# A change to a kernel

A Trainium2 kernel in Tile for eight cores. Each change is traced through the code before it is run; then its result is given, and at the end why.

## The inputs

From the reference program:

~~~python
kernel_name = 'mk_adaln_d1_jaxref_r8_046fdc'
~~~

The reference program's inputs, by name, type and shape, before any split over the cores:

~~~text
L0_attn_hidden_states: bfloat16 [2, 512, 512]
L0_attn_w_qa: bfloat16 [512, 192]
L0_attn_g_qa: bfloat16 [192]
L0_attn_w_qb: bfloat16 [192, 6144]
L0_attn_w_kva: bfloat16 [512, 128]
L0_attn_g_kva: bfloat16 [64]
L0_attn_w_kvb: bfloat16 [64, 8192]
L0_attn_w_o: bfloat16 [4096, 512]
L0_ffn_lora_A: bfloat16 [8, 16, 512]
L0_ffn_lora_B: bfloat16 [8, 512, 16]
L0_ffn_W: bfloat16 [512, 512]
L0_ffn_bias: bfloat16 [512]
L0_ffn_lora_weights: bfloat16 [8]
L0_c: bfloat16 [2, 512]
L0_wmod: bfloat16 [512, 3072]
~~~

## The kernel

This version passes the check below.

~~~python
import numpy as np
import ml_dtypes
import concourse.bass as bass
import concourse.tile as tile
from concourse import mybir
from concourse.libnrt import (
    TRN2_NUM_CORES_PER_NODE,
    PhysicalAddress,
    get_dma_mask_from_physical,
    logical_to_physical_core_id,
)
BF = mybir.dt.bfloat16
F32 = mybir.dt.float32
AF = mybir.ActivationFunctionType
ALU = mybir.AluOpType
NODE = TRN2_NUM_CORES_PER_NODE
QK = 192
LN_EPS = 1e-5
RMS_EPS = 1e-6
def input_shard_spec():
    heads = ("core_b", "hbm")
    return {
        "L0_attn_hidden_states": ("core_a", heads, None),
        "L0_attn_w_qb": (None, heads),
        "L0_attn_w_kvb": (None, heads),
        "L0_attn_w_o": (heads, None),
        "L0_c": ("core_a", None),
    }
def _rope_tables():
    inv = 1.0 / 10000.0 ** (np.arange(0, 64, 2, dtype=np.float32) / 64.0)
    freqs = np.outer(np.arange(512, dtype=np.float32), inv).astype(np.float32)
    emb = np.concatenate([freqs, freqs], -1)
    cos = np.cos(emb)
    sin = np.sin(emb)
    sin[:, :32] *= -1.0
    return cos, sin
def _q_tables():
    cos, sin = _rope_tables()
    c2 = np.concatenate([cos.T, cos.T], 0)
    s2 = np.concatenate([sin.T, sin.T], 0)
    return np.concatenate([c2, s2], 1).astype(ml_dtypes.bfloat16)
def _k_tables():
    cos, sin = _rope_tables()
    return np.concatenate([cos, sin], 1).astype(np.float32)
def _bits(mask):
    return [e for e in range(16) if mask >> e & 1]
def _spread(src, dsts, per):
    taken, out = 0, []
    for d in dsts:
        mine = [e for e in _bits(get_dma_mask_from_physical(src, d)) if not taken >> e & 1][:per]
        assert len(mine) == per
        m = sum(1 << e for e in mine)
        taken |= m
        out.append(m)
    return out
def _chip(arm):
    base = arm.logical - arm.logical % 8
    phys = [logical_to_physical_core_id(lg % NODE, arm.node_id_4 & 1, trn_type="TRN2")
            for lg in range(base, base + 8)]
    return arm.logical % 8, phys
def _send(arm, phys, to, mask, src, dst, sem):
    return bass.RemoteDMATransfer(
        dma_engine_mask=mask, srcs=[src],
        dsts=[bass.Dst(dst, rid=arm.pa.rid, pnc=PhysicalAddress.from_phys(phys[to]).pnc, write_sem=sem)],
        alu_op=bass.HOSTGEN_ALU_COPY)
def kernel(tc, ins, outs):
    from contextlib import ExitStack
    with ExitStack() as st:
        _kernel(st, tc, ins, outs)
def _kernel(st, tc, ins, outs):
    nc = tc.nc
    ET = mybir.EngineType
    x_d = ins["L0_attn_hidden_states"]
    c_d = ins["L0_c"]
    wmod_d = ins["L0_wmod"]
    wqa_d = ins["L0_attn_w_qa"]
    wkva_d = ins["L0_attn_w_kva"]
    gqa_d = ins["L0_attn_g_qa"]
    gkva_d = ins["L0_attn_g_kva"]
    wqb_d = ins["L0_attn_w_qb"]
    wkvb_d = ins["L0_attn_w_kvb"]
    wo_d = ins["L0_attn_w_o"]
    la_d = ins["L0_ffn_lora_A"]
    lb_d = ins["L0_ffn_lora_B"]
    fw_d = ins["L0_ffn_W"]
    fb_d = ins["L0_ffn_bias"]
    lw_d = ins["L0_ffn_lora_weights"]
    out_d = outs[0]
    qt_const = nc.inline_tensor(_q_tables(), name="qtab")
    kt_const = nc.inline_tensor(_k_tables(), name="ktab")
    sb = st.enter_context(tc.sbuf_pool(name="sb", bufs=1))
    psS = st.enter_context(tc.psum_pool(name="psS", bufs=2))
    psA = st.enter_context(tc.psum_pool(name="psA", bufs=2))
    psO = st.enter_context(tc.psum_pool(name="psO", bufs=2))
    def T(shape, dt, name):
        return sb.tile(shape, dt, name=name)
    def PS(dt=F32):
        return psS.tile([128, 1024 if dt == F32 else 2048], dt, name="ps_s", tag="s")
    def PA(dt=F32):
        return psA.tile([128, 512 if dt == F32 else 1024], dt, name="ps_a", tag="a")
    def PO(dt=F32):
        return psO.tile([128, 512 if dt == F32 else 1024], dt, name="ps_o", tag="o")
    x = T([128, 512], BF, "x")
    cT = T([128, 4], BF, "cT")
    wmC = T([128, 4, 512], BF, "wmC")
    wmS = T([128, 4, 512], BF, "wmS")
    wmG = T([128, 4, 512], BF, "wmG")
    wmB = T([128, 4, 1536], BF, "wmB")
    wqa = T([128, 4, 192], BF, "wqa")
    wkva = T([128, 4, 128], BF, "wkva")
    wqb = T([96, 2, 8, 192], BF, "wqb")
    wkvb = T([128, 4, 256], BF, "wkvb")
    wo = T([128, 8, 512], BF, "wo")
    qtab = T([128, 2, 512], BF, "qtab")
    ktab = T([128, 128], F32, "ktab")
    gq_b = T([128, 192], BF, "gq_b")
    gk_b = T([128, 64], BF, "gk_b")
    lA = T([128, 512], BF, "lA")
    lB = [T([128, 8, 16], BF, "lB%d" % i) for i in range(4)]
    fW = T([128, 4, 512], BF, "fW")
    coef = T([128, 1], BF, "coef")
    fb = T([1, 512], BF, "fb")
    snd = T([128, 584], BF, "snd")
    kv = T([128, 4, 584], BF, "kv")
    recv = [T([128, 4, 256], BF, "recv%d" % i) for i in range(2)]
    fin = [T([128, 8, 256], BF, "fin%d" % i) for i in range(2)]
    part = [T([128, 4, 2, 128], BF, "part%d" % i) for i in range(2)]
    res = [T([128, 256], BF, "res%d" % i) for i in range(2)]
    cc = st.enter_context(tc.collective(
        replica_groups=[list(range(8))],
        shared_outs=[kv[:], recv[0][:], recv[1][:], fin[0][:], fin[1][:]], sems=5))
    st.enter_context(tc.manual_schedule(engines={ET.PE, ET.Activation, ET.DVE, ET.Pool, ET.SP}))
    nc.scalar.preload_act_table_set("natural_log_exp_and_others")
    nc.scalar.dma_start(out=cT[:], in_=c_d[0, :].rearrange("(p j) -> p j", p=128))
    wm_v = wmod_d[:, :].rearrange("(p j) f -> p j f", p=128)
    nc.sync.dma_start(out=x[:], in_=x_d[0, :, :])
    nc.sync.dma_start(out=wmS[:], in_=wm_v[:, :, 0:512])
    nc.sync.dma_start(out=wmC[:], in_=wm_v[:, :, 512:1024])
    nc.sync.dma_start(out=wqa[:], in_=wqa_d[:, :].rearrange("(p j) f -> p j f", p=128))
    nc.sync.dma_start(out=wkva[:], in_=wkva_d[:, :].rearrange("(p j) f -> p j f", p=128))
    nc.sync.dma_start(out=wqb[:], in_=wqb_d[:, :].rearrange("(k p) (h c) -> p k h c", p=96, h=8))
    for e in range(2):
        nc.sync.dma_start(out=wkvb[64 * e:64 * e + 64, :, :],
                          in_=wkvb_d[:, :].rearrange("l (r e c) -> e l r c", r=4, e=2)[e])
    nc.sync.dma_start(out=qtab[:], in_=qt_const[:, :].rearrange("p (a t) -> p a t", a=2))
    ident_t = T([128, 128], BF, "ident")
    ident = ident_t[:]
    ones = T([128, 128], BF, "ones")
    nc.vector.memset(ones[:], 1.0)
    nc.gpsimd.affine_select(out=ident, in_=ones[:], pattern=[[-1, 128]], base=0, channel_multiplier=1,
                            compare_op=ALU.is_equal, fill=0.0)
    pid = nc.gpsimd.partition_id()
    nc.gpsimd.dma_start(out=ktab[:], in_=kt_const[bass.ds((pid % 4) * 128, 128), :])
    nc.gpsimd.dma_start(out=gq_b[:], in_=gqa_d[:].partition_broadcast(128))
    nc.gpsimd.dma_start(out=gk_b[:], in_=gkva_d[:].partition_broadcast(128))
    nc.gpsimd.dma_start(out=coef[:], in_=lw_d[:].unsqueeze(1).to_broadcast([8, 16]))
    eps = T([128, 2], F32, "eps")
    nc.vector.memset(eps[:, 0:1], LN_EPS)
    nc.vector.memset(eps[:, 1:2], 1e-18)
    nc.vector.memset(snd[:], 1.0)
    meanm = T([128, 128], BF, "meanm")
    nc.vector.memset(meanm[:], 1.0 / 512)
    sig = T([128, 4], F32, "sig")
    siluT = T([128, 4], BF, "siluT")
    nc.scalar.activation(sig[:], cT[:], AF.Exp, scale=-1.0)
    nc.vector.tensor_scalar(sig[:], sig[:], 1.0, None, ALU.add)
    nc.vector.reciprocal(sig[:], sig[:])
    nc.vector.tensor_tensor(siluT[:], cT[:], sig[:], ALU.mult)
    def h4(ap):
        return ap.rearrange("p (h q) -> p q h", q=4)
    def modcols(ps, n, w):
        for kc in range(4):
            for j in range(4):
                nc.tensor.matmul(ps[:, n + kc:n + kc + 1], lhsT=w(j, kc), rhs=siluT[:, j:j + 1],
                                 start=(j == 0), stop=(j == 3))
    def lnstats(src, tag):
        s6 = T([128, 6], F32, "s6" + tag)
        mv = T([128, 2], F32, "mv" + tag)
        rs = T([128, 1], F32, "rs" + tag)
        nc.vector.bn_stats(s6[:], src)
        nc.vector.bn_aggr(mv[:], s6[:])
        nc.scalar.activation(rs[:], mv[:, 1:2], AF.Ln, bias=eps[:, 0:1])
        nc.scalar.activation(rs[:], rs[:], AF.Exp, scale=-0.5)
        return mv, rs
    mv, rs = lnstats(x[:], "1")
    xn = T([128, 512], BF, "xn")
    xnT = T([128, 4, 128], BF, "xnT")
    hT = T([128, 4, 128], BF, "hT")
    nc.vector.tensor_scalar(xn[:], x[:], mv[:, 0:1], rs[:, 0:1], ALU.subtract, ALU.mult)
    xps = PO(BF)
    for j in range(4):
        nc.tensor.transpose(xps[:, j * 128:(j + 1) * 128], h4(xn[:])[:, j, :], ident)
    nc.scalar.copy(xnT[:], xps[:, 0:512].rearrange("p (j t) -> p j t", j=4))
    ms = PO()
    modcols(ms, 0, lambda j, kc: h4(wmS[:, j, :])[:, kc, :])
    sa = T([128, 4], F32, "sa")
    ca1 = T([128, 4], F32, "ca1")
    nc.vector.tensor_copy(sa[:], ms[:, 0:4])
    mc = PA()
    modcols(mc, 0, lambda j, kc: h4(wmC[:, j, :])[:, kc, :])
    nc.vector.tensor_scalar(ca1[:], mc[:, 0:4], 1.0, None, ALU.add)
    for j in range(4):
        nc.vector.tensor_scalar(hT[:, j, :], xnT[:, j, :], ca1[:, j:j + 1], sa[:, j:j + 1], ALU.mult, ALU.add)
    z = PS()
    for j in range(4):
        nc.tensor.matmul(z[:, 0:192], lhsT=hT[:, j, :], rhs=wqa[:, j, :], start=(j == 0), stop=(j == 3))
    for j in range(4):
        nc.tensor.matmul(z[:, 192:256], lhsT=hT[:, j, :], rhs=wkva[:, j, 0:64], start=(j == 0), stop=(j == 3))
    z2 = PA()
    for j in range(4):
        nc.tensor.matmul(z2[:, 0:64], lhsT=hT[:, j, :], rhs=wkva[:, j, 64:128], start=(j == 0), stop=(j == 3))
    zq, zk, zr = z[:, 0:192], z[:, 192:256], z2[:, 0:64]
    ssq = T([128, 2], F32, "ssq")
    junk = T([128, 256], BF, "junk")
    rinv = T([128, 2], F32, "rinv")
    kin = T([128, 192], BF, "kin")
    qc = T([128, 192], BF, "qc")
    kr1 = T([128, 64], F32, "kr1")
    kr2 = T([128, 64], F32, "kr2")
    nc.scalar.activation(junk[:, 0:192], zq, AF.Square, scale=192.0 ** -0.5, accum_out=ssq[:, 0:1])
    nc.scalar.activation(junk[:, 192:256], zk, AF.Square, scale=64.0 ** -0.5, accum_out=ssq[:, 1:2])
    nc.vector.tensor_tensor(kr1[:], zr, ktab[:, 0:64], ALU.mult)
    nc.vector.tensor_tensor(kr2[:, 0:32], zr[:, 32:64], ktab[:, 64:96], ALU.mult)
    nc.vector.tensor_tensor(kr2[:, 32:64], zr[:, 0:32], ktab[:, 96:128], ALU.mult)
    nc.vector.tensor_tensor(kin[:, 64:128], kr1[:], kr2[:], ALU.add)
    nc.scalar.activation(rinv[:], ssq[:], AF.Ln, bias=eps[:, 1:2])
    nc.scalar.activation(rinv[:], rinv[:], AF.Exp, scale=0.5)
    nc.vector.tensor_scalar(rinv[:], rinv[:], RMS_EPS, None, ALU.add)
    nc.vector.reciprocal(rinv[:], rinv[:])
    nc.vector.scalar_tensor_tensor(
        kin[:].rearrange("p (a c) -> p a c", a=3)[:, 0:3:2, :], zk.unsqueeze(1).to_broadcast([128, 2, 64]),
        rinv[:, 1:2], gk_b[:].unsqueeze(1).to_broadcast([128, 2, 64]), ALU.mult, ALU.mult)
    nc.vector.scalar_tensor_tensor(qc[:], zq, rinv[:, 0:1], gq_b[:], ALU.mult, ALU.mult)
    wqT = T([128, 8, 2, 96], BF, "wqT")
    wkT = T([128, 8, 64], BF, "wkT")
    wvT = T([128, 8, 64], BF, "wvT")
    WA = T([96, 2, 8, 64], BF, "WA")
    WR = T([96, 2, 8, 64], BF, "WR")
    WB = T([96, 2, 8, 64], BF, "WB")
    for k in range(2):
        nc.gpsimd.tensor_copy(WR[:, k, :, :], wqb[:, k, :, 128:192])
        nc.gpsimd.tensor_copy(WB[:, k, :, 0:32], wqb[:, k, :, 160:192])
        nc.gpsimd.tensor_copy(WB[:, k, :, 32:64], wqb[:, k, :, 128:160])
    nc.gpsimd.tensor_copy(snd[:, 512:576], kin[:, 0:64])
    def wq_half(half):
        ps = PS(BF)
        pv = ps[:, 0:768].rearrange("p (h k c) -> p h k c", h=4, k=2)
        for h in range(4):
            for k in range(2):
                nc.tensor.transpose(pv[:, h, k, :], wqb[:, k, 4 * half + h, 0:128], ident[0:96, 0:96])
        return pv
    pv0 = wq_half(0)
    tk = PO(BF)
    for e in range(2):
        nc.tensor.transpose(tk[:, e * 128:e * 128 + 128], kin[:, 64 - 64 * e:192 - 64 * e], ident)
    tq = PO(BF)
    for k in range(2):
        nc.tensor.transpose(tq[0:96, k * 128:(k + 1) * 128], qc[:, k * 96:(k + 1) * 96], ident)
    nc.scalar.copy(snd[:, 256:512], tk[:, 0:256])
    nc.vector.tensor_copy(snd[0:96, 0:256], tq[0:96, 0:256])
    for arm in tc.SwitchCoreId([ET.Pool], n=4 * NODE):
        rank, phys = _chip(arm)
        b0 = rank - rank % 4
        masks = _spread(phys[rank], phys[b0:b0 + 4], 4)
        cc.remote_dma_fused([_send(arm, phys, b0 + j, masks[j], snd[:], kv[:, rank % 4, :], cc.sems[0].sem)
                             for j in range(4)])
    cc.wait_inc(cc.sems[0], 16, acquire=[kv[:]])
    nc.gpsimd.memset(wo[0:1, 0, 0:2], 0.0)
    nc.sync.dma_start(out=wo[:], in_=wo_d[:, :].rearrange("(h p) f -> p h f", p=128))
    nc.sync.dma_start(out=wmG[:], in_=wm_v[:, :, 1024:1536])
    nc.sync.dma_start(out=wmB[:], in_=wm_v[:, :, 1536:3072])
    nc.sync.dma_start(out=fb[:], in_=fb_d[:].unsqueeze(0))
    nc.sync.dma_start(out=fW[:], in_=fw_d[:, :].rearrange("(c p) f -> p c f", p=128))
    for oc in range(4):
        nc.sync.dma_start(out=lB[oc][:], in_=lb_d[:, oc * 128:(oc + 1) * 128, :].rearrange("n p r -> p n r"))
    nc.sync.dma_start(out=lA[:], in_=la_d[:, :, :].rearrange("n r f -> (n r) f"))
    nc.vector.tensor_copy(wqT[:, 0:4, :, :], pv0)
    pv1 = wq_half(1)
    ps = PO(BF)
    for r in range(4):
        nc.tensor.transpose(ps[:, r * 128:(r + 1) * 128], wkvb[:, r, 0:128], ident)
    nc.scalar.copy(wqT[:, 4:8, :, :], pv1)
    nc.vector.tensor_copy(wkT[:], ps[:, 0:512].rearrange("p (h l) -> p h l", h=8))
    mps = PS()
    for k in range(2):
        for h in range(8):
            nc.tensor.matmul(mps[0:96, k * 512 + (h ^ 1) * 64:k * 512 + (h ^ 1) * 64 + 64],
                             lhsT=wqT[:, h, k, :], rhs=wkT[:, h, :], start=True, stop=True)
    for k, cp in ((0, nc.vector.tensor_copy), (1, nc.scalar.copy)):
        cp(WA[:, k, :, :], mps[0:96, k * 512:(k + 1) * 512].rearrange("p (h c) -> p h c", h=8))
    ps = PO(BF)
    for r in range(4):
        nc.tensor.transpose(ps[:, r * 128:(r + 1) * 128], wkvb[:, r, 128:256], ident)
    nc.vector.tensor_copy(wvT[:], ps[:, 0:512].rearrange("p (h l) -> p h l", h=8))
    Q = T([128, 8, 512], BF, "Q")
    O = T([128, 4, 8, 64], BF, "O")
    OT = T([128, 4, 512], BF, "OT")
    L = T([128, 8, 4], F32, "L")
    Wvo = T([128, 4, 512], BF, "Wvo")
    ga = T([128, 4], F32, "ga")
    Ps = {}
    def qcT(k):
        return kv[0:96, :, k * 128:(k + 1) * 128]
    def KT(h, kt):
        return kv[:, kt, 256 + 128 * (h % 2):384 + 128 * (h % 2)]
    def qproj(r):
        t1 = sb.tile([128, 512], BF, name="t1", tag="t1", bufs=2)
        t2 = sb.tile([128, 512], BF, name="t2", tag="t2", bufs=2)
        a, rr, b = PA(), PA(), PO()
        for dst, w in ((rr, WR), (b, WB), (a, WA)):
            for k in range(2):
                nc.tensor.matmul(dst[:], lhsT=w[:, k, 2 * r:2 * r + 2, :].rearrange("p h c -> p (h c)"), rhs=qcT(k),
                                 start=(k == 0), stop=(k == 1))
        nc.vector.tensor_tensor(t1[:], rr[:], qtab[:, 0, :], ALU.mult)
        nc.vector.tensor_tensor(t2[:], b[:], qtab[:, 1, :], ALU.mult)
        nc.scalar.copy(Q[64:128, 2 * r, :], a[64:128, :])
        nc.scalar.copy(Q[0:64, 2 * r + 1, :], a[0:64, :])
        nc.vector.tensor_tensor(Q[0:64, 2 * r, :], t1[0:64, :], t2[0:64, :], ALU.add)
        nc.vector.tensor_tensor(Q[64:128, 2 * r + 1, :], t1[64:128, :], t2[64:128, :], ALU.add)
    def S(h):
        P = sb.tile([128, 4, 512], BF, name="P", tag="P", bufs=3)
        Ps[h] = P
        for half in range(2):
            s = PS()
            for i in range(2):
                kt = 2 * half + i
                nc.tensor.matmul(s[:, i * 512:(i + 1) * 512], lhsT=KT(h, kt), rhs=Q[:, h, :],
                                 start=True, stop=True)
            nc.scalar.activation(P[:, 2 * half:2 * half + 2, :], s[:].rearrange("p (k t) -> p k t", k=2),
                                 AF.Exp, scale=QK ** -0.5)
    def PV(h):
        P = Ps.pop(h)
        o = PO()
        ov = o[:, 0:260].rearrange("p (q f) -> p q f", q=4)
        for qt in range(4):
            for kt in range(4):
                nc.tensor.matmul(ov[:, qt, :], lhsT=P[:, kt, qt * 128:(qt + 1) * 128],
                                 rhs=kv[:, kt, 512:577], start=(kt == 0), stop=(kt == 3))
        nc.vector.reciprocal(L[:, h, :], ov[:, :, 64])
        nc.vector.tensor_tensor(O[:, :, h, :], ov[:, :, 0:64],
                                L[:, h, :].unsqueeze(2).to_broadcast([128, 4, 64]), ALU.mult)
    def otrans(r):
        ps = PO(BF)
        for qt in range(4):
            nc.tensor.transpose(ps[:, qt * 128:(qt + 1) * 128],
                                O[:, qt, 2 * r:2 * r + 2, :].rearrange("p e l -> p (e l)"), ident)
        nc.vector.tensor_copy(OT[:, r, :], ps[:, 0:512])
    def wvo(r):
        ps = PO()
        for e in range(2):
            nc.tensor.matmul(ps[64 * e:64 * e + 64, :], lhsT=wvT[:, 2 * r + e, :], rhs=wo[:, 2 * r + e, :],
                             start=True, stop=True)
        nc.vector.tensor_copy(Wvo[:, r, :], ps[:])
    def gatecol(src, dst, tag):
        sg = T([128, 4], F32, "sg" + tag)
        mg = T([128, 4], F32, "mg" + tag)
        nc.vector.tensor_scalar(sg[:], src, 0.0, 0.5, ALU.is_ge, ALU.subtract)
        nc.scalar.activation(mg[:], src, AF.Abs, scale=2.0)
        nc.vector.scalar_tensor_tensor(dst, mg[:], 0.5, sg[:], ALU.max, ALU.mult)
    def acc(ps, hc, rs):
        for r in rs:
            nc.tensor.matmul(ps[:, 0:512], lhsT=h4(Wvo[:, r, :])[:, hc, :], rhs=OT[:, r, :],
                             start=(r == 0), stop=(r == 3))
    def evac(ps, hc):
        dst = part[hc // 2][:, :, hc % 2, :]
        src = ps[:, 0:512].rearrange("p (j t) -> p j t", j=4)
        if hc % 2 == 0:
            nc.scalar.mul(dst, src, ga[:, hc:hc + 1])
        else:
            nc.vector.tensor_scalar(dst, src, ga[:, hc:hc + 1], None, ALU.mult)
    mods = T([128, 12], F32, "mods")
    cb1 = T([128, 4], F32, "cb1")
    gb = T([128, 4], F32, "gb")
    fbc = T([128, 4], F32, "fbc")
    sbrep = T([128, 4, 128], BF, "sbrep")
    fbrep = T([128, 4, 128], BF, "fbrep")
    dg = T([128, 4, 128], BF, "dg")
    BT = T([128, 512], BF, "BT")
    W2u = T([128, 4, 512], BF, "W2u")
    W2c = T([128, 4, 512], BF, "W2c")
    W2 = T([128, 4, 512], BF, "W2")
    coef2 = T([128, 1], F32, "coef2")
    def mod_ga():
        g = PO()
        modcols(g, 0, lambda j, kc: h4(wmG[:, j, :])[:, kc, :])
        gatecol(g[:, 0:4], ga[:], "a")
    def mod_b():
        m = PO()
        modcols(m, 0, lambda j, kc: h4(wmB[:, j, 0:512])[:, kc, :])
        modcols(m, 4, lambda j, kc: h4(wmB[:, j, 512:1024])[:, kc, :])
        modcols(m, 8, lambda j, kc: wmB[:, j, 1024 + kc * 128:1152 + kc * 128])
        for oc in range(4):
            nc.tensor.matmul(m[:, 12 + oc:13 + oc], lhsT=fb[0:1, oc * 128:(oc + 1) * 128], rhs=ones[0:1, 0:1],
                             start=True, stop=True)
        nc.vector.tensor_copy(mods[:], m[:, 0:12])
        nc.vector.tensor_copy(fbc[:], m[:, 12:16])
        nc.vector.tensor_scalar(cb1[:], mods[:, 4:8], 1.0, None, ALU.add)
        gatecol(mods[:, 8:12], gb[:], "b")
        nc.vector.tensor_scalar(coef2[:], coef[:], 2.0, None, ALU.mult)
        for oc in range(4):
            nc.gpsimd.tensor_scalar(dg[:, oc, :], ident, gb[:, oc:oc + 1], None, ALU.mult)
        nc.gpsimd.tensor_copy(sbrep[:], mods[:, 0:4].unsqueeze(2).to_broadcast([128, 4, 128]))
        nc.gpsimd.tensor_copy(fbrep[:], fbc[:].unsqueeze(2).to_broadcast([128, 4, 128]))
    def w_bt():
        ps = PO()
        for oc in range(4):
            nc.tensor.matmul(ps[:, oc * 128:(oc + 1) * 128], lhsT=lB[oc][:].rearrange("p n r -> p (n r)"),
                             rhs=dg[:, oc, :], start=True, stop=True)
        nc.vector.tensor_scalar(BT[:], ps[:], coef2[:, 0:1], None, ALU.mult)
    def w_eff(kc):
        ps = PO()
        nc.tensor.matmul(ps[:], lhsT=h4(lA[:])[:, kc, :], rhs=BT[:], start=True, stop=False)
        for oc in range(4):
            nc.tensor.matmul(ps[:, oc * 128:(oc + 1) * 128], lhsT=h4(fW[:, oc, :])[:, kc, :],
                             rhs=dg[:, oc, :], start=False, stop=(oc == 3))
        nc.vector.tensor_copy(W2u[:, kc, :], ps[:])
        nc.gpsimd.tensor_scalar(W2c[:, kc, :], W2u[:, kc, :], cb1[:, kc:kc + 1], None, ALU.mult)
    def w_center():
        ps = PO()
        for kc in range(4):
            nc.tensor.matmul(ps[:], lhsT=meanm[:], rhs=W2c[:, kc, :], start=(kc == 0), stop=(kc == 3))
        for kc in range(4):
            nc.vector.tensor_tensor(W2[:, kc, :], W2c[:, kc, :], ps[:], ALU.subtract)
    qproj(0)
    qproj(1)
    S(0)
    S(1)
    PV(0)
    qproj(2)
    S(2)
    PV(1)
    otrans(0)
    wvo(0)
    S(3)
    PV(2)
    qproj(3)
    S(4)
    PV(3)
    otrans(1)
    wvo(1)
    mod_ga()
    S(5)
    PV(4)
    wvo(2)
    mod_b()
    S(6)
    PV(5)
    otrans(2)
    wvo(3)
    w_bt()
    w_eff(0)
    S(7)
    w_eff(1)
    PV(6)
    a01 = [PA(), PA()]
    for hc in range(2):
        acc(a01[hc], hc, range(3))
    PV(7)
    LO, HI = 1e-30, 1e30
    lc = T([128, 32], F32, "lc")
    bad = T([128, 32], BF, "bad")
    flag = T([1, 1], mybir.dt.int32, "flag")
    Lf = L[:].rearrange("p h q -> p (h q)")
    nc.vector.tensor_scalar(lc[:], Lf, LO, HI, ALU.max, ALU.min)
    nc.vector.tensor_tensor(bad[:], lc[:], Lf, ALU.not_equal)
    a23 = [PS(), PS()]
    for hc in range(2):
        acc(a23[hc], 2 + hc, range(3))
    otrans(3)
    bps = PO()
    nc.tensor.matmul(bps[0:1, 0:32], lhsT=ones[:, 0:1], rhs=bad[:], start=True, stop=True)
    nc.vector.tensor_reduce(flag[:], bps[0:1, 0:32], mybir.AxisListType.X, ALU.max)
    for hc in range(4):
        p = (a01 + a23)[hc]
        acc(p, hc, [3])
        evac(p, hc)
    redo = nc.values_load(flag[0:1, 0:1], engines=[ET.PE, ET.Activation, ET.DVE, ET.Pool, ET.SP],
                          min_val=0, max_val=128)
    Pf = T([128, 512], BF, "Pf")
    PfT = T([128, 4, 128], BF, "PfT")
    nmx = T([128, 1], F32, "nmx")
    li = T([128, 1], F32, "li")
    with tc.If(redo != 0, preferred_fallthrough_block=False):
        with tc.For_i(0, 4, 1, hint_engines=()) as r:
            with tc.For_i(0, 4, 1, hint_engines=()) as qt:
                for e in range(2):
                    s = PS()
                    off = 256 + 128 * e
                    nc.tensor.matmul(s[:, 0:512],
                                     lhsT=Q[:].rearrange("p h t -> p (h t)")[:, bass.ds(r * 1024 + qt * 128 + e * 512, 128)],
                                     rhs=kv[:, :, off:off + 128], start=True, stop=True)
                    nc.vector.tensor_reduce(nmx[:], s[:, 0:512], mybir.AxisListType.X, ALU.max)
                    nc.vector.tensor_scalar(nmx[:], nmx[:], -QK ** -0.5, None, ALU.mult)
                    nc.scalar.activation(Pf[:], s[:, 0:512], AF.Exp, scale=QK ** -0.5, bias=nmx[:, 0:1])
                    tp = PO(BF)
                    for kt in range(4):
                        nc.tensor.transpose(tp[:, kt * 128:(kt + 1) * 128], Pf[:, kt * 128:(kt + 1) * 128], ident)
                    nc.vector.tensor_copy(PfT[:], tp[:, 0:512].rearrange("p (k q) -> p k q", k=4))
                    o = PO()
                    for kt in range(4):
                        nc.tensor.matmul(o[:, 0:65], lhsT=PfT[:, kt, :], rhs=kv[:, kt, 512:577],
                                         start=(kt == 0), stop=(kt == 3))
                    nc.vector.reciprocal(li[:], o[:, 64:65])
                    nc.vector.tensor_scalar(
                        O[:].rearrange("p q h l -> p (q h l)")[:, bass.ds(qt * 512 + r * 128 + e * 64, 64)],
                        o[:, 0:64], li[:, 0:1], None, ALU.mult)
        for r in range(4):
            otrans(r)
        for hc in range(4):
            p = PS()
            acc(p, hc, range(4))
            evac(p, hc)
    for half in range(2):
        for arm in tc.SwitchCoreId([ET.Pool], n=4 * NODE):
            rank, phys = _chip(arm)
            b0 = rank - rank % 4
            masks = _spread(phys[rank], phys[b0:b0 + 4], 4)
            cc.remote_dma_fused([_send(arm, phys, b0 + j, masks[j], part[half][:, j, :, :],
                                       recv[half][:, rank % 4, :], cc.sems[1 + half].sem)
                                 for j in range(4)])
    w_eff(2)
    w_eff(3)
    w_center()
    x2v = PO()
    for kc in range(4):
        nc.tensor.matmul(x2v[:], lhsT=sbrep[:, kc, :], rhs=W2u[:, kc, :], start=(kc == 0), stop=False)
    for oc in range(4):
        nc.tensor.matmul(x2v[:, oc * 128:(oc + 1) * 128], lhsT=fbrep[:, oc, :], rhs=dg[:, oc, :],
                         start=False, stop=False)
    x2T = [T([128, 2, 128], BF, "x2T%d" % i) for i in range(2)]
    x2 = T([128, 512], F32, "x2")
    for half in range(2):
        xs = PA()
        for j in range(2):
            nc.tensor.matmul(xs[:, j * 128:(j + 1) * 128], lhsT=h4(x[:])[:, 2 * half + j, :], rhs=ident,
                             start=(j == 0), stop=False)
        cc.wait_inc(cc.sems[1 + half], 16, acquire=[recv[half][:]])
        for s in range(4):
            nc.tensor.matmul(xs[:, 0:256], lhsT=ident, rhs=recv[half][:, s, :], start=False, stop=(s == 3))
        cp = nc.scalar.copy if half == 0 else nc.vector.tensor_copy
        cp(x2T[half][:], xs[:, 0:256].rearrange("p (j t) -> p j t", j=2))
    x2r = PS()
    for dst, first in ((x2r, True), (x2v, False)):
        for j in range(4):
            nc.tensor.matmul(h4(dst[:, 0:512])[:, j, :], lhsT=x2T[j // 2][:, j % 2, :], rhs=ident,
                             start=(first and j == 0), stop=(j == 3))
    mv2, rs2 = lnstats(x2r[:, 0:512], "2")
    nc.scalar.copy(x2[:], x2v[:])
    y = PS()
    for half in range(2):
        for j in range(4):
            nc.tensor.matmul(y[:, half * 512:half * 512 + 256], lhsT=x2T[j // 2][:, j % 2, :],
                             rhs=W2[:, j, half * 256:(half + 1) * 256], start=(j == 0), stop=(j == 3))
    for half in range(2):
        nc.vector.scalar_tensor_tensor(res[half][:], y[:, half * 512:half * 512 + 256], rs2[:, 0:1],
                                       x2[:, half * 256:(half + 1) * 256], ALU.mult, ALU.add)
    for arm in tc.SwitchCoreId([ET.Pool, ET.SP], n=4 * NODE):
        rank, phys = _chip(arm)
        mask = get_dma_mask_from_physical(phys[rank], phys[0])
        mask = sum(1 << e for e in _bits(mask)[:8])
        for half in range(2):
            cc.remote_dma_fused([_send(arm, phys, 0, mask, res[half][:], fin[half][:, rank, :],
                                       cc.sems[3 + half].sem)])
        if rank == 0:
            for half in range(2):
                cc.wait_inc(cc.sems[3 + half], 64, acquire=[fin[half][:]])
                nc.sync.dma_start(
                    out=out_d[:, :, half * 256:(half + 1) * 256].rearrange("b (t p) f -> p (b t) f", p=128),
                    in_=fin[half][:])
~~~

## The check

Each version is built for the chip and then run in the instruction-level simulator with its race detector on. The run must end, and the outputs must be finite and agree with the reference within bounds. A version can fail by a data race, a semaphore race, a deadlock, NaN or inf, wrong values, a read of memory that it has not written, or a refusal by the build. The simulator fills memory that was never written with NaN and refuses most reads of bytes that still belong to an earlier tile. Tile gives a tile its slot at its first write; tiles of one tag take their slots in the order in which the code first writes them, while other ready work may be reordered; a deadlock over slots is found when the kernel is built. The race detector takes semaphore waits and drains, with what follows from them, as order. Queue order serves between TensorE's matmuls and transposes, except in the row-tile case below; on another engine it does not order a compute instruction's write after an earlier compute instruction's read, whatever the distance. It also counts as data races, when nothing orders them, two engines on one PSUM bank and 32-partition quadrant, reads included; two matmuls from different row tiles of one tiling mode into one bank and quadrant; and two Pool instructions in which different Q7 cores both read or both write the same 16 partitions, the cores being counted from each operand's start partition. A wait on an engine's compute instruction covers its earlier compute instructions. Most reads of SBUF or PSUM bytes last written under another tensor's name are refused, padding included.

## Change 1, to the kernel above

~~~diff
--- before.py
+++ after.py
@@ -158,8 +158,6 @@
     nc.vector.memset(eps[:, 0:1], LN_EPS)
     nc.vector.memset(eps[:, 1:2], 1e-18)
     nc.vector.memset(snd[:], 1.0)
-    meanm = T([128, 128], BF, "meanm")
-    nc.vector.memset(meanm[:], 1.0 / 512)
     sig = T([128, 4], F32, "sig")
     siluT = T([128, 4], BF, "siluT")
     nc.scalar.activation(sig[:], cT[:], AF.Exp, scale=-1.0)
@@ -317,17 +315,15 @@
         nc.scalar.copy(Q[0:64, 2 * r + 1, :], a[0:64, :])
         nc.vector.tensor_tensor(Q[0:64, 2 * r, :], t1[0:64, :], t2[0:64, :], ALU.add)
         nc.vector.tensor_tensor(Q[64:128, 2 * r + 1, :], t1[64:128, :], t2[64:128, :], ALU.add)
-    def S(h):
-        P = sb.tile([128, 4, 512], BF, name="P", tag="P", bufs=3)
-        Ps[h] = P
-        for half in range(2):
-            s = PS()
-            for i in range(2):
-                kt = 2 * half + i
-                nc.tensor.matmul(s[:, i * 512:(i + 1) * 512], lhsT=KT(h, kt), rhs=Q[:, h, :],
-                                 start=True, stop=True)
-            nc.scalar.activation(P[:, 2 * half:2 * half + 2, :], s[:].rearrange("p (k t) -> p k t", k=2),
-                                 AF.Exp, scale=QK ** -0.5)
+    def S(h, half):
+        if half == 0:
+            Ps[h] = sb.tile([128, 4, 512], BF, name="P", tag="P", bufs=3)
+        s = PS()
+        for i in range(2):
+            kt = 2 * half + i
+            nc.tensor.matmul(s[:, i * 512:(i + 1) * 512], lhsT=KT(h, kt), rhs=Q[:, h, :], start=True, stop=True)
+        nc.scalar.activation(Ps[h][:, 2 * half:2 * half + 2, :], s[:].rearrange("p (k t) -> p k t", k=2),
+                             AF.Exp, scale=QK ** -0.5)
     def PV(h):
         P = Ps.pop(h)
         o = PO()
@@ -371,36 +367,43 @@
     mods = T([128, 12], F32, "mods")
     cb1 = T([128, 4], F32, "cb1")
     gb = T([128, 4], F32, "gb")
-    fbc = T([128, 4], F32, "fbc")
-    sbrep = T([128, 4, 128], BF, "sbrep")
-    fbrep = T([128, 4, 128], BF, "fbrep")
+    cs = T([128, 4, 2], BF, "cs")
+    fbz = T([128, 4, 2], BF, "fbz")
+    crow = T([2, 512], BF, "crow")
+    rsum = T([2, 128], BF, "rsum")
+    sel = T([2, 128], BF, "sel")
+    zo = T([128, 2], BF, "zo")
     dg = T([128, 4, 128], BF, "dg")
     BT = T([128, 512], BF, "BT")
     W2u = T([128, 4, 512], BF, "W2u")
-    W2c = T([128, 4, 512], BF, "W2c")
     W2 = T([128, 4, 512], BF, "W2")
     coef2 = T([128, 1], F32, "coef2")
+    nc.gpsimd.memset(fbz[:], 0.0)
+    nc.gpsimd.memset(sel[:], 0.0)
+    nc.gpsimd.memset(sel[0:1, :], 1.0)
+    nc.gpsimd.memset(zo[:, 0:1], 0.0)
+    nc.gpsimd.memset(zo[:, 1:2], 1.0)
     def mod_ga():
         g = PO()
         modcols(g, 0, lambda j, kc: h4(wmG[:, j, :])[:, kc, :])
         gatecol(g[:, 0:4], ga[:], "a")
     def mod_b():
         m = PO()
+        modcols(m, 8, lambda j, kc: wmB[:, j, 1024 + kc * 128:1152 + kc * 128])
         modcols(m, 0, lambda j, kc: h4(wmB[:, j, 0:512])[:, kc, :])
         modcols(m, 4, lambda j, kc: h4(wmB[:, j, 512:1024])[:, kc, :])
-        modcols(m, 8, lambda j, kc: wmB[:, j, 1024 + kc * 128:1152 + kc * 128])
         for oc in range(4):
             nc.tensor.matmul(m[:, 12 + oc:13 + oc], lhsT=fb[0:1, oc * 128:(oc + 1) * 128], rhs=ones[0:1, 0:1],
                              start=True, stop=True)
         nc.vector.tensor_copy(mods[:], m[:, 0:12])
-        nc.vector.tensor_copy(fbc[:], m[:, 12:16])
+        nc.vector.tensor_copy(fbz[:, :, 0], m[:, 12:16])
+        gatecol(mods[:, 8:12], gb[:], "b")
         nc.vector.tensor_scalar(cb1[:], mods[:, 4:8], 1.0, None, ALU.add)
-        gatecol(mods[:, 8:12], gb[:], "b")
+        nc.vector.tensor_copy(cs[:, :, 0], mods[:, 0:4])
+        nc.vector.tensor_scalar(cs[:, :, 1], cb1[:], -1.0 / 512, None, ALU.mult)
         nc.vector.tensor_scalar(coef2[:], coef[:], 2.0, None, ALU.mult)
         for oc in range(4):
             nc.gpsimd.tensor_scalar(dg[:, oc, :], ident, gb[:, oc:oc + 1], None, ALU.mult)
-        nc.gpsimd.tensor_copy(sbrep[:], mods[:, 0:4].unsqueeze(2).to_broadcast([128, 4, 128]))
-        nc.gpsimd.tensor_copy(fbrep[:], fbc[:].unsqueeze(2).to_broadcast([128, 4, 128]))
     def w_bt():
         ps = PO()
         for oc in range(4):
@@ -414,47 +417,59 @@
             nc.tensor.matmul(ps[:, oc * 128:(oc + 1) * 128], lhsT=h4(fW[:, oc, :])[:, kc, :],
                              rhs=dg[:, oc, :], start=False, stop=(oc == 3))
         nc.vector.tensor_copy(W2u[:, kc, :], ps[:])
-        nc.gpsimd.tensor_scalar(W2c[:, kc, :], W2u[:, kc, :], cb1[:, kc:kc + 1], None, ALU.mult)
-    def w_center():
+        nc.scalar.mul(W2[:, kc, :], ps[:], cb1[:, kc:kc + 1])
+    def w_rows():
         ps = PO()
         for kc in range(4):
-            nc.tensor.matmul(ps[:], lhsT=meanm[:], rhs=W2c[:, kc, :], start=(kc == 0), stop=(kc == 3))
-        for kc in range(4):
-            nc.vector.tensor_tensor(W2[:, kc, :], W2c[:, kc, :], ps[:], ALU.subtract)
+            nc.tensor.matmul(ps[0:2, :], lhsT=cs[:, kc, :], rhs=W2u[:, kc, :], start=(kc == 0), stop=False)
+        for oc in range(4):
+            nc.tensor.matmul(ps[0:2, oc * 128:(oc + 1) * 128], lhsT=fbz[:, oc, :], rhs=dg[:, oc, :],
+                             start=False, stop=(oc == 3))
+        nc.vector.tensor_copy(crow[:], ps[0:2, :])
     qproj(0)
     qproj(1)
-    S(0)
-    S(1)
+    S(0, 0)
+    S(0, 1)
+    S(1, 0)
     PV(0)
+    S(1, 1)
     qproj(2)
-    S(2)
+    S(2, 0)
     PV(1)
+    S(2, 1)
+    wvo(0)
     otrans(0)
-    wvo(0)
-    S(3)
+    S(3, 0)
     PV(2)
+    S(3, 1)
     qproj(3)
-    S(4)
+    S(4, 0)
     PV(3)
-    otrans(1)
+    S(4, 1)
     wvo(1)
     mod_ga()
-    S(5)
+    otrans(1)
+    S(5, 0)
     PV(4)
+    S(5, 1)
     wvo(2)
     mod_b()
-    S(6)
+    S(6, 0)
     PV(5)
-    otrans(2)
+    S(6, 1)
     wvo(3)
     w_bt()
+    otrans(2)
+    S(7, 0)
+    PV(6)
     w_eff(0)
-    S(7)
+    S(7, 1)
     w_eff(1)
-    PV(6)
     a01 = [PA(), PA()]
     for hc in range(2):
         acc(a01[hc], hc, range(3))
+    a23 = [PS(), None]
+    acc(a23[0], 2, range(3))
     PV(7)
     LO, HI = 1e-30, 1e30
     lc = T([128, 32], F32, "lc")
@@ -463,19 +478,16 @@
     Lf = L[:].rearrange("p h q -> p (h q)")
     nc.vector.tensor_scalar(lc[:], Lf, LO, HI, ALU.max, ALU.min)
     nc.vector.tensor_tensor(bad[:], lc[:], Lf, ALU.not_equal)
-    a23 = [PS(), PS()]
-    for hc in range(2):
-        acc(a23[hc], 2 + hc, range(3))
-    otrans(3)
+    a23[1] = PS()
+    acc(a23[1], 3, range(3))
     bps = PO()
     nc.tensor.matmul(bps[0:1, 0:32], lhsT=ones[:, 0:1], rhs=bad[:], start=True, stop=True)
     nc.vector.tensor_reduce(flag[:], bps[0:1, 0:32], mybir.AxisListType.X, ALU.max)
+    otrans(3)
     for hc in range(4):
-        p = (a01 + a23)[hc]
-        acc(p, hc, [3])
-        evac(p, hc)
+        acc((a01 + a23)[hc], hc, [3])
     redo = nc.values_load(flag[0:1, 0:1], engines=[ET.PE, ET.Activation, ET.DVE, ET.Pool, ET.SP],
-                          min_val=0, max_val=128)
+                          skip_runtime_bounds_check_because="only compared with zero")
     Pf = T([128, 512], BF, "Pf")
     PfT = T([128, 4, 128], BF, "PfT")
     nmx = T([128, 1], F32, "nmx")
@@ -484,7 +496,7 @@
         with tc.For_i(0, 4, 1, hint_engines=()) as r:
             with tc.For_i(0, 4, 1, hint_engines=()) as qt:
                 for e in range(2):
-                    s = PS()
+                    s = PO()
                     off = 256 + 128 * e
                     nc.tensor.matmul(s[:, 0:512],
                                      lhsT=Q[:].rearrange("p h t -> p (h t)")[:, bass.ds(r * 1024 + qt * 128 + e * 512, 128)],
@@ -507,26 +519,20 @@
         for r in range(4):
             otrans(r)
         for hc in range(4):
-            p = PS()
-            acc(p, hc, range(4))
-            evac(p, hc)
-    for half in range(2):
-        for arm in tc.SwitchCoreId([ET.Pool], n=4 * NODE):
-            rank, phys = _chip(arm)
-            b0 = rank - rank % 4
-            masks = _spread(phys[rank], phys[b0:b0 + 4], 4)
+            acc((a01 + a23)[hc], hc, range(4))
+    for hc in range(4):
+        evac((a01 + a23)[hc], hc)
+    for arm in tc.SwitchCoreId([ET.Pool], n=4 * NODE):
+        rank, phys = _chip(arm)
+        b0 = rank - rank % 4
+        masks = _spread(phys[rank], phys[b0:b0 + 4], 4)
+        for half in range(2):
             cc.remote_dma_fused([_send(arm, phys, b0 + j, masks[j], part[half][:, j, :, :],
                                        recv[half][:, rank % 4, :], cc.sems[1 + half].sem)
                                  for j in range(4)])
     w_eff(2)
     w_eff(3)
-    w_center()
-    x2v = PO()
-    for kc in range(4):
-        nc.tensor.matmul(x2v[:], lhsT=sbrep[:, kc, :], rhs=W2u[:, kc, :], start=(kc == 0), stop=False)
-    for oc in range(4):
-        nc.tensor.matmul(x2v[:, oc * 128:(oc + 1) * 128], lhsT=fbrep[:, oc, :], rhs=dg[:, oc, :],
-                         start=False, stop=False)
+    w_rows()
     x2T = [T([128, 2, 128], BF, "x2T%d" % i) for i in range(2)]
     x2 = T([128, 512], F32, "x2")
     for half in range(2):
@@ -540,17 +546,27 @@
         cp = nc.scalar.copy if half == 0 else nc.vector.tensor_copy
         cp(x2T[half][:], xs[:, 0:256].rearrange("p (j t) -> p j t", j=2))
     x2r = PS()
-    for dst, first in ((x2r, True), (x2v, False)):
+    x2v = PO()
+    y = PS()
+    for j in range(4):
+        nc.tensor.matmul(h4(x2r[:, 0:512])[:, j, :], lhsT=x2T[j // 2][:, j % 2, :], rhs=ident,
+                         start=(j == 0), stop=(j == 3))
+    rp = PA()
+    for j in range(4):
+        nc.tensor.matmul(rp[0:2, 0:128], lhsT=zo[:], rhs=x2T[j // 2][:, j % 2, :], start=(j == 0), stop=(j == 3))
+    nc.scalar.copy(rsum[:], rp[0:2, 0:128])
+    mv2, rs2 = lnstats(x2r[:, 0:512], "2")
+    nc.tensor.matmul(x2v[:], lhsT=sel[:], rhs=crow[:], start=True, stop=False)
+    for j in range(4):
+        nc.tensor.matmul(h4(x2v[:])[:, j, :], lhsT=x2T[j // 2][:, j % 2, :], rhs=ident,
+                         start=False, stop=(j == 3))
+    nc.scalar.copy(x2[:], x2v[:])
+    for half in range(2):
+        yh = y[:, half * 512:half * 512 + 256]
         for j in range(4):
-            nc.tensor.matmul(h4(dst[:, 0:512])[:, j, :], lhsT=x2T[j // 2][:, j % 2, :], rhs=ident,
-                             start=(first and j == 0), stop=(j == 3))
-    mv2, rs2 = lnstats(x2r[:, 0:512], "2")
-    nc.scalar.copy(x2[:], x2v[:])
-    y = PS()
-    for half in range(2):
-        for j in range(4):
-            nc.tensor.matmul(y[:, half * 512:half * 512 + 256], lhsT=x2T[j // 2][:, j % 2, :],
-                             rhs=W2[:, j, half * 256:(half + 1) * 256], start=(j == 0), stop=(j == 3))
+            nc.tensor.matmul(yh, lhsT=x2T[j // 2][:, j % 2, :],
+                             rhs=W2[:, j, half * 256:(half + 1) * 256], start=(j == 0), stop=False)
+        nc.tensor.matmul(yh, lhsT=rsum[:], rhs=crow[:, half * 256:(half + 1) * 256], start=False, stop=True)
     for half in range(2):
         nc.vector.scalar_tensor_tensor(res[half][:], y[:, half * 512:half * 512 + 256], rs2[:, 0:1],
                                        x2[:, half * 256:(half + 1) * 256], ALU.mult, ALU.add)
~~~

### Trace

1. Hunks in order.
 - `meanm` and its memset go.
 - `S(h)` becomes `S(h, half)`: tags "P" (3 slots) and "s" (2).
 - `sbrep`, `fbrep`, `fbc`, `W2c` go; `cs`, `fbz`, `crow`, `rsum`, `sel`, `zo` arrive, with five Pool memsets.
 - `mod_b` reorders its column groups and fills `fbz` and `cs`.
 - `w_eff` adds a ScalarE read of `ps`; `w_rows` replaces `w_center`.
 - The main sequence interleaves halves of S; `a23` is split; `otrans(3)` and `bps` change places.
 - `values_load` swaps its bounds for a skip argument.
 - The redo loop takes `s` from tag "o", and evacuation leaves the If.
 - Two send switches become one.
 - The tail gains `rp`, `rsum`, and a bias through `sel` and `crow`.

2. Can a removed name still be read? `meanm`, `W2c` were used in `w_center`; `sbrep`, `fbrep` in the old `x2v` loops; `fbc` in `mod_b`. All those readers are in removed lines. `ones`, `gb`, `dg` stay.

3. S halves. `S(0,0)` makes P0 and fills kt 0,1; `S(0,1)` fills kt 2,3. `S(1,0)` then precedes `PV(0)`, which reads only P0. At the middle, `S(3,0)` needs a fourth P; `PV(0)` stands earlier and frees slot 0. At the end, `S(7,0)` follows `PV(5)`, with P6 live, and takes P4's slot; `PV(4)` is done. Q heads: `S(4,0)` needs `qproj(2)`, and `S(6,0)` needs `qproj(3)`; both are earlier. No cycle.

4. Moved transposes and products. `otrans(2)` reads heads 4 and 5 after `PV(5)`. `acc(..., range(3))` reads `OT` 0..2 and `Wvo` 0..2, all written before. `otrans(3)` follows `PV(7)`, and only then comes `acc(..., [3])`; `wvo(3)` is earlier still.

5. Do long-lived PSUM tiles starve a tag? `a01` holds both "a" slots from before `PV(7)` until the evacuation after the If; the next PA is `xs`, after it. `a23[0]` follows `S(7,1)`, the last score tile, and takes `S(7,0)`'s slot; `a23[1]` takes `S(7,1)`'s, freed by its Exp. Both "s" slots then stay held through the If. A `PS()` inside the If would be stuck, but the new line is `s = PO()`. Per trip of e the tag order is s, tp, o in two slots: o reuses s's slot after the Exp has read s; the next s reuses tp's after the `PfT` copy; the next tp waits for o's readers. `bps` and `otrans(3)`'s tile have their readers before the If. This turns over without a cycle.

6. The If path and evacuation. If taken, `acc(..., range(4))` restarts with r==0 and `start=True`, replacing the sums with rewritten `OT`. If skipped, the earlier sums stand. `evac` reads either way, and no evacuation precedes the rewrite, so `part` is written once per element. Tile supplies the waits across the block. ScalarE and VectorE evacuate distinct tiles, thus distinct banks.

7. `w_eff`: VectorE's `tensor_copy(W2u...)` and ScalarE's `mul(W2...)` read the same bank with no data dependence. Is that a collision? The Trainium skill's page on PSUM counts read against read as one. Tile, however, serializes any same-bank pair of two engines within a tensor, and both read the one tile `ps`. `cb1` is written in `mod_b`, before `w_eff(0)`; it is an F32 per-partition scale, legal for ScalarE.

8. Groups in `mod_b`: columns 8..11 first, then 0..3, 4..7, 12..15. Each column group runs start to stop before the next opens, so a later start clears bits of finished sums only, and data stays. `mods` copies 0:12 after all.

9. Pool memsets. `sel[:]` then `sel[0:1, :]` overlap at partition 0: a WAW on Pool, tracked by Tile; both start at partition 0, so the same Q7 core handles it. `zo` columns are disjoint, with the same core mapping. `fbz` is zeroed by Pool, then column 0 is overwritten by VectorE: cross-engine WAW, tracked by Tile. Column 1 stays 0. `cs` gets both columns from VectorE. No byte is read unwritten: `crow` is fully copied from `ps[0:2, :]`, `rsum` fully from `rp[0:2, 0:128]`.

10. `w_rows`: `cs[:, kc, :]` is [128,2], `W2u` [128,512], giving [2,512] in one bank. kc=0 starts and covers all 512 columns; kc=1..3 add; the four `fbz` matmuls add 128 columns each. Row 0 = shift·W2u + bias·gate; row 1 = −Σ cb1·W2u/512. All four `W2u` exist, as `w_eff(2)` and `w_eff(3)` precede it.

11. Does the algebra hold? `zo` column 1 is ones, so `rp` row 1 is Σ over 512 channels of x2, and row 0 is 0. The last y matmul adds Σx2·(−ΣW/512) = −mean·ΣW, which is exactly the centering formerly done in `W2`. Chunks match: `W2[:, j]` rows and `x2T` chunk j are both channel 4p+j. `sel` row 0 is ones, row 1 zeros, so `x2v` begins as `crow[0]` and the four strided transposing matmuls add x2. Rounding `rsum` and `crow` to bf16 costs about 2^-9 relative on small terms; the residual is added in fp32.

12. Flags in the tail: `x2v` starts with 512 columns, so bits are set on every column before the accumulating writes. `yh` half 0 is one bank, half 1 another; each starts at j==0, and `rsum` closes it. K=2 matmuls share a bank with K=128 ones: could that be a row-tile race? A K=2 operand starts at partition 0, the same row start as the full-height ones; there are not two row tiles of one tiling mode. TensorE queue order serves.

13. Slots in the tail: x2r and y take the "s" slots of a23[0], a23[1], whose evacuations are earlier. `rp` takes xs half 0's slot after its ScalarE copy. `x2v` takes an "o" slot freed by `w_eff(3)`.

14. Sends: one arm now sends both halves, on `cc.sems[1]` and `cc.sems[2]`. Each receiver gets 4 sources × 4 engines = 16 per semaphore; the waits ask 16. Different semaphores for different buffers, so no increments mix. Pool must see all of `part` written; `evac` of hc 0..3 precedes.

15. `skip_runtime_bounds_check_because` is a builder argument whose definition is not printed. `redo` is only compared with 0 and never indexes memory, so dropping the bounds loses nothing downstream.

16. Space: W2c (4 KiB per partition), sbrep, fbrep and meanm leave; crow (1 KiB) and small tiles come. The total falls.

17. Weighing: no fault was found. The riskiest new access is the ScalarE read of `ps` beside VectorE's in `w_eff`, closed by Tile's same-bank serialization on `nc.scalar.mul(W2[:, kc, :], ps[:], cb1[:, kc:kc + 1])`. The PSUM tiles held through the If come next, closed by `s = PO()`. The residual doubt is the unseen builder argument. The forecast is a pass.

Verdict before the run: it passes the check (chance of passing: 85 in 100).

### Result

The version passed the check.

## Why change 1 passed

A near version deadlocked:

~~~text
concourse.bass_interp.DeadlockException: Deadlock detected!
Tile ps_s_1387 (needed by I-1373, BassTileLoopBlock from kernel.py::496) is waiting for a slot of tag 's' of pool 'psS' (bufs=2); all of that tag's slots are held by ps_s_1316, ps_s_1344.
If the tiles on a line above must be live at the same time, raise bufs= for their tag or give some of them another tag.
Core 0 deadlocked waiting for tile slot ps_s_1387 (space=PSUM, bytes=524288, tag=Some("s_psS_98")) in instruction I-1373
Core 0, ins I-1424, InstMatmult from kernel.py::341 deadlocked waiting for instruction I-1422, InstTensorScalarPtr from kernel.py::516 to complete in instruction I-1424
[cut]
~~~

From that version to this one:

~~~diff
--- before.py
+++ after.py
@@ -497,5 +497,5 @@
             with tc.For_i(0, 4, 1, hint_engines=()) as qt:
                 for e in range(2):
-                    s = PS()
+                    s = PO()
                     off = 256 + 128 * e
                     nc.tensor.matmul(s[:, 0:512],
~~~

The easiest place to break was PSUM tag "s", which has 2 slots. After the change `a23 = [PS(), None]` and `a23[1] = PS()` are filled before the If, and their last readers are `evac((a01 + a23)[hc], hc)` after it. Both slots therefore stay held across the whole redo block, whether or not it is taken. Any `PS()` inside the If needs a third slot, and nothing frees one before the block ends.

The line that keeps this right is `s = PO()`. Tag "o" enters the loop with its earlier tiles `bps` and that of `otrans(3)` already read. Per e, the tiles s, tp and o rotate through its 2 slots: o waits for the Exp that reads s, and the next s waits for the `PfT` copy of tp.

The near version differs only in `s = PS()`. Its message says ps_s_1387, needed by the loop block, waits for tag 's' while ps_s_1316 and ps_s_1344 hold it; the message does not name them in the code's terms, but the two a23 tiles are the last two `PS()` tiles before the block and the only ones read after it. The rule comes from code and message together: a tag's slots must not all be held by tiles whose release lies after the block that asks for another. Tile finds this deadlock when the kernel is built, so no program reaches a chip.

The trace in hindsight. The forecast was right. Step 5 decided it: it counted both "s" slots held through the If, said that a `PS()` there "would be stuck", and walked the two "o" slots. The near version's message confirms that count. Step 17 put the `w_eff` bank read first and this second; the run shows the second to be the demonstrated risk.

Recounted: P7 takes P4's slot (7 and 4 agree modulo 3), 4 sources times 4 engines make 16, `x2v` takes the slot of `w_eff(3)`, and W2c is 4 KiB. Step 15 rested on a builder argument that is not printed; the pass settles that the build accepts it. The pass also settles, for the checker only, the bank read of step 7 and the K=2 matmuls of step 12.

To carry over. When a change moves the last read of PSUM tiles past an If or loop block, count the slots of their tag held across it, and check that no tile inside the block asks for that tag once they are all taken.
